# A change to a kernel

A Trainium2 kernel in raw Bass. Each change is traced through the code before it is run; then its result is given, and at the end why.

## The inputs

From the reference program:

~~~python
kernel_name = 'mk_dlrm_tower_d1_rec_r8_db43e5'
~~~

The reference program's inputs, by name, type and shape:

~~~text
r_dense_x: float32 [512, 128]
ids: int32 [512, 26]
tbl_0: float32 [1000, 128]
tbl_1: float32 [1250, 128]
tbl_2: float32 [1250, 128]
tbl_3: float32 [12500, 128]
tbl_4: float32 [1000, 128]
tbl_5: float32 [1250, 128]
tbl_6: float32 [12500, 128]
tbl_7: float32 [1000, 128]
tbl_8: float32 [125000, 128]
tbl_9: float32 [1250, 128]
tbl_10: float32 [1250, 128]
tbl_11: float32 [1000, 128]
tbl_12: float32 [1000, 128]
tbl_13: float32 [1000, 128]
tbl_14: float32 [1250, 128]
tbl_15: float32 [1000, 128]
tbl_16: float32 [12500, 128]
tbl_17: float32 [1000, 128]
tbl_18: float32 [12500, 128]
tbl_19: float32 [12500, 128]
tbl_20: float32 [1250, 128]
tbl_21: float32 [1250, 128]
tbl_22: float32 [12500, 128]
tbl_23: float32 [1000, 128]
tbl_24: float32 [1250, 128]
tbl_25: float32 [12500, 128]
W_top1: float32 [479, 512]
b_top1: float32 [512]
W_top2: float32 [512, 256]
b_top2: float32 [256]
W_top3: float32 [256, 1]
~~~

## The kernel

This version passes the check below.

~~~python
from contextlib import ExitStack
import numpy as np
import concourse.bass as bass
from concourse import mybir
P = 128
B = 512
D = 128
N_FIELDS = 26
N_SLOTS = 27
N1, N2 = 512, 256
TILES = B // P
Q = 4
G = P // Q
PAD = 32
ONEHOT = [0, 4, 7, 11, 1, 12, 13, 15, 17, 23]
FIELD_ROWS = [1250 if f == 1 else 1000 for f in ONEHOT]
CHUNKS = [-(-n // P) for n in FIELD_ROWS]
MAX_CHUNKS = max(CHUNKS)
GATHERED = [f for f in range(N_FIELDS) if f not in ONEHOT]
NG = len(GATHERED)
NO = len(ONEHOT)
SLOT_FIELD = [N_FIELDS] + GATHERED + ONEHOT
BANKS = [range(n, n + 4) for n in range(1, NG + 1, 4)]
LAST_BANKS = BANKS[:-1] + [range(NG - 3, NG), range(NG, NG + 1)]
BANK_SLOTS = [BANKS] * (TILES - 1) + [LAST_BANKS]
TR_BEFORE = [sum(len(banks) for banks in BANK_SLOTS[:t]) for t in range(TILES + 1)]
TR_OUT = [[sum((len(banks) + 1 - p) // 2 for banks in BANK_SLOTS[:t]) for t in range(TILES + 1)] for p in (0, 1)]
DVE_CHUNKS = {8: ((0, 1), (2,), (3, 4)), 10: ((0, 1, 2), (3,), (4, 5))}
SHARED_COLS = {8: 192, 10: 368}
DVE_PARTS = 4
SPREAD_AT = (0, 32)
SPREAD_ROWS = SPREAD_AT[1] + NO
WARM_UP = (4, 10)
WEIGHTS_AFTER = 9
TABLES = 2
WEIGHTS = 6 * 16
REST = 4
NJ = N_SLOTS - 1
SET_G = 8
HALF = Q // 2
SETS = G // SET_G
GRAM_BANKS = 3
RECTS = [(1, 2)] + [(j, 3) for j in range(3, N_SLOTS, 3)]
NC = 3
def shared(o):
    return sum(len(cs) for cs in DVE_CHUNKS[CHUNKS[o]])
def act_cols(o):
    return (CHUNKS[o] - shared(o)) * B - SHARED_COLS[CHUNKS[o]]
def rest_pieces(o):
    at = [CHUNKS[o] * r // REST for r in range(REST + 1)]
    return [slice(at[r], at[r + 1]) for r in range(REST)]
def rect_at(r):
    return sum(nj * (j0 + nj - 1) for j0, nj in RECTS[:r])
N_PACKED = rect_at(len(RECTS))
assert N_PACKED <= NC * P
ACT_RECTS_EARLY = [8, 7, 6]
ACT_RECTS_LATE = [5, 4]
LAST_CHUNKS = (2, 1, 0)
assert rect_at(7) <= 2 * P and rect_at(5) <= P and rect_at(6) >= P
EARLY_J = RECTS[6][0] - 1
ALU = mybir.AluOpType
ACT = mybir.ActivationFunctionType
F32 = mybir.dt.float32
F16 = mybir.dt.float16
F32R = mybir.dt.float32r
BF16 = mybir.dt.bfloat16
I32 = mybir.dt.int32
def tower(nc, dense, ids, ids_by_field, tables, w1_pairs, w1_dense, b1, w2, b2, w3, out):
    with ExitStack() as ctx:
        def sb(name, shape, dt=F32):
            return ctx.enter_context(nc.sbuf_tensor(name, shape, dt))
        def psum(name, shape):
            return ctx.enter_context(nc.psum_tensor(name, shape, F32))
        def sem(name):
            return ctx.enter_context(nc.semaphore(name))
        ids_sb = sb("ids_sb", [P, TILES, N_FIELDS], I32)
        dense_sb = sb("dense_sb", [P, TILES, D])
        rows = sb("rows", [P, TILES, NG, D])
        xt = sb("xt", [P, TILES, P, PAD])
        dense_t = sb("dense_t", [P, TILES, P])
        gram_sb = sb("gram_sb", [P, NJ, G])
        pairs = sb("pairs", [P, NJ, PAD])
        packed = sb("packed", [P, NC * P])
        pairs_t = sb("pairs_t", [P, NC, P])
        h1 = sb("h1", [P, N1 // P, P])
        h2 = sb("h2", [P, N2 // P, P])
        y_sb = sb("y_sb", [P, TILES])
        w1p_sb = sb("w1p_sb", [P, NC, N1])
        w1d_sb = sb("w1d_sb", [P, N1])
        w2_sb = sb("w2_sb", [P, N1 // P, N2])
        w3_sb = sb("w3_sb", [P, N2 // P])
        b1_sb = sb("b1_sb", [P, N1 // P])
        b2_sb = sb("b2_sb", [P, N2 // P])
        ident = sb("ident", [P, P])
        zeros = sb("zeros", [P, B], BF16)
        row_of = sb("row_of", [P, MAX_CHUNKS], I32)
        field_of = sb("field_of", [P, NO], I32)
        row_f = sb("row_f", [P, MAX_CHUNKS])
        row_neg = sb("row_neg", [P, MAX_CHUNKS])
        field_ids = sb("field_ids", [NO, B], I32)
        field_ids16 = sb("field_ids16", [P, B], F16)
        ids_again = sb("ids_again", [SPREAD_ROWS, B], F16)
        select = sb("select", [P, NO, P], F16)
        select_again = sb("select_again", [SPREAD_ROWS, NO, P], F16)
        onehot = sb("onehot", [P, 2, MAX_CHUNKS, B], F32R)
        table = sb("table", [P, TABLES, MAX_CHUNKS, D])
        high = sb("high", [P, 2, MAX_CHUNKS, D], F32R)
        low = sb("low", [P, 2, MAX_CHUNKS, D], F32R)
        def four(bank):
            return bank[:].rearrange("d (s p) -> d s p", s=4)
        tr_ps = [psum(f"tr_ps{i}", [P, 4, P]) for i in range(2)]
        gram_ps = [psum(f"gram_ps{i}", [P, 512]) for i in range(GRAM_BANKS)]
        act_ps = psum("act_ps", [P, 512])
        dve_ps = psum("dve_ps", [P, 512])
        top_ps = psum("top_ps", [P, 4, P])
        pick_ps = gram_ps[1:]
        ids_ps_dve = [dve_ps, gram_ps[0]]
        ids_ps_act = [act_ps[:], top_ps[:].rearrange("p c n -> p (c n)")]
        first_tr = [tr_ps[0], tr_ps[1], four(act_ps), four(gram_ps[0])]
        dense_ps = four(dve_ps)
        h1_ps = [act_ps[:, 0:P], act_ps[:, P:2 * P], dve_ps[:, 0:P], dve_ps[:, P:2 * P]]
        h1_ps_last = [act_ps[:, 0:P], tr_ps[1][:, 0, :], dve_ps[:, 0:P], tr_ps[0][:, 0, :]]
        back_ps_last = [gram_ps[2][:, 0:P], gram_ps[1][:, 0:P], gram_ps[0][:, 0:P]]
        h2_ps = [top_ps[:, 0, :], top_ps[:, 1, :]]
        h2_ps_last = [act_ps[:, 0:P], dve_ps[:, 0:P]]
        y_ps = top_ps[:, 2, 0:1]
        ids_in = sem("ids_in")
        dense_in = sem("dense_in")
        weights_in = sem("weights_in")
        field_ids_in = sem("field_ids_in")
        table_in = [sem(f"table_in{i}") for i in range(TABLES)]
        gathered = [[sem(f"gathered{t}_{n}") for n in range(len(BANK_SLOTS[t]))] for t in range(TILES)]
        zeros_ready = sem("zeros_ready")
        ident_zero = sem("ident_zero")
        ident_ready = sem("ident_ready")
        row_ready = sem("row_ready")
        pad_zero = sem("pad_zero")
        row_f_ready = sem("row_f_ready")
        row_neg_ready = sem("row_neg_ready")
        select_ready = sem("select_ready")
        ids16_zero = sem("ids16_zero")
        ids16_ready = sem("ids16_ready")
        spread_again = sem("spread_again")
        ids_spread = sem("ids_spread")
        distance_ready = sem("distance_ready")
        high_ready = sem("high_ready")
        onehot_dve = sem("onehot_dve")
        onehot_act = sem("onehot_act")
        low_ready = sem("low_ready")
        pick_done = sem("pick_done")
        pick_out = sem("pick_out")
        dense_ready = sem("dense_ready")
        dense_out = sem("dense_out")
        tr_ready = sem("tr_ready")
        tr_out_dve = sem("tr_out_dve")
        tr_out_act = sem("tr_out_act")
        gram_ready = sem("gram_ready")
        gram_out_dve = sem("gram_out_dve")
        gram_out_act = sem("gram_out_act")
        pairs_ready = sem("pairs_ready")
        packed_dve = sem("packed_dve")
        packed_act = sem("packed_act")
        last_packed_act = sem("last_packed_act")
        last_back_ready = sem("last_back_ready")
        last_back_out = [sem(f"last_back_out{c}") for c in range(NC)]
        back_ready = sem("back_ready")
        back_out_dve = sem("back_out_dve")
        back_out_act = sem("back_out_act")
        h1_ready = sem("h1_ready")
        h1_out_dve = sem("h1_out_dve")
        h1_out_act = sem("h1_out_act")
        h2_ready = sem("h2_ready")
        h2_out_dve = sem("h2_out_dve")
        h2_out_act = sem("h2_out_act")
        y_ready = sem("y_ready")
        y_out = sem("y_out")
        stored = sem("stored")
        block = ctx.enter_context(nc.Block())
        def gram_block(s, q):
            return gram_sb[PAD * q:PAD * q + NJ, :, s * SET_G:(s + 1) * SET_G]
        def gram_block_ps(t, s, q):
            v = gram_ps[(t * SETS + s) % GRAM_BANKS][PAD * q:PAD * q + NJ, 0:SET_G * HALF * NJ]
            v = v.rearrange("i (g n) -> i g n", g=SET_G)
            r = q % HALF
            return v[:, :, r * NJ:(r + 1) * NJ].rearrange("i g j -> i j g")
        def group_order(bank, w):
            return bank[:, 0:w, :].rearrange("d s (q g) -> d g q s", q=Q)
        def tr_bank(t, n):
            return first_tr[n] if t == 0 else tr_ps[n % 2]
        def on_dve(t, n):
            return n in (0, 3) if t == 0 else n % 2 == 0
        def tile_slots(t, n):
            slots = BANK_SLOTS[t][n]
            return xt[:, t, :, slots[0]:slots[-1] + 1].rearrange("d (g q) s -> d g q s", q=Q)
        def rect(r):
            j0, nj = RECTS[r]
            ni = j0 + nj - 1
            to = packed[:, rect_at(r):rect_at(r) + nj * ni].rearrange("p (j i) -> p j i", j=nj)
            return to, pairs[:, j0 - 1:j0 - 1 + nj, 0:ni]
        @block.sync
        def _(sp):
            sp.dma_start(ids_sb[:], ids.rearrange("(p t) f -> p t f", t=TILES)).then_inc(ids_in, 16)
            for o, f in enumerate(ONEHOT):
                if o == TABLES:
                    sp.wait_ge(select_ready, 1)
                    sp.dma_start(select_again[SPREAD_AT[1]:SPREAD_ROWS], select[0:NO]).then_inc(spread_again, 16)
                    sp.wait_ge(ids16_ready, 1)
                    sp.dma_start(ids_again[SPREAD_AT[1]:SPREAD_ROWS], field_ids16[0:NO]).then_inc(spread_again, 16)
                if o >= TABLES:
                    sp.wait_ge(low_ready, REST * (o - TABLES + 1))
                sp.dma_start(table[:, o % TABLES, 0:CHUNKS[o]], tables[f].rearrange("(p c) d -> p c d", c=CHUNKS[o])
                             ).then_inc(table_in[o % TABLES], 16)
                if o == TABLES - 1:
                    sp.dma_start(dense_sb[:], dense.rearrange("(p t) d -> p t d", t=TILES)).then_inc(dense_in, 16)
                if o == WEIGHTS_AFTER:
                    sp.dma_start(w1p_sb[:], w1_pairs).then_inc(weights_in, 16)
                    sp.dma_start(w1d_sb[:], w1_dense).then_inc(weights_in, 16)
                    sp.dma_start(w2_sb[:], w2.rearrange("(c k) n -> k c n", k=P)).then_inc(weights_in, 16)
                    sp.dma_start(w3_sb[:], w3).then_inc(weights_in, 16)
                    sp.dma_start(b1_sb[:], b1).then_inc(weights_in, 16)
                    sp.dma_start(b2_sb[:], b2).then_inc(weights_in, 16)
            sp.wait_ge(y_out, TILES)
            sp.dma_start(out.rearrange("(p t) o -> p (t o)", t=TILES), y_sb[:]).then_inc(stored, 16)
            sp.wait_ge(stored, 16)
        @block.gpsimd
        def _(pool):
            pool.memset(ident[:], 0.0).then_inc(ident_zero, 1)
            pool.iota(field_of[:], pattern=[[1, NO]], base=0, channel_multiplier=0).then_inc(row_ready, 1)
            pool.iota(row_of[:], pattern=[[P, MAX_CHUNKS]], base=0, channel_multiplier=1).then_inc(row_ready, 1)
            pool.wait_ge(ident_zero, 1)
            pool.affine_select(out=ident[:], in_=ident[:], compare_op=ALU.not_equal, fill=1.0, base=0,
                               pattern=[[-1, P]], channel_multiplier=1).then_inc(ident_ready, 1)
            pool.wait_ge(ids_in, 16)
            for t in range(TILES):
                for n in range(len(BANK_SLOTS[t])):
                    for s in BANK_SLOTS[t][n]:
                        f = SLOT_FIELD[s]
                        pool.indirect_dma_start(rows[:, t, s - 1, :], None, tables[f],
                                                bass.IndirectOffsetOnAxis(ids_sb[:, t, f:f + 1], 0)
                                                ).then_inc(gathered[t][n], 16)
        @block.scalar
        def _(act):
            act.dma_start(field_ids[:], ids_by_field).then_inc(field_ids_in, 16)
            def picked(o):
                act.wait_ge(pick_done, o + 1)
                act.activation(xt[:, :, :, NG + 1 + o], pick_ps[o % 2][:].rearrange("d (t p) -> d t p", t=TILES),
                               ACT.Copy).then_inc(pick_out, 1)
            def transposed(t, banks):
                for n in banks:
                    if not on_dve(t, n):
                        act.wait_ge(tr_ready, TR_BEFORE[t] + n + 1)
                        act.activation(tile_slots(t, n), group_order(tr_bank(t, n), len(BANK_SLOTS[t][n])), ACT.Copy
                                       ).then_inc(tr_out_act, 1)
            def gram(t, sets=range(SETS)):
                for s in sets:
                    act.wait_ge(gram_ready, t * SETS + (s + 1))
                    for q in (0, 1):
                        last = act.activation(gram_block(s, q), gram_block_ps(t, s, q), ACT.Copy)
                    last.then_inc(gram_out_act, 1)
            def back(n):
                act.wait_ge(back_ready, n)
                act.activation(pairs_t[:, 0:NC - 1, :].rearrange("k c p -> k (c p)"), gram_ps[0][:, 0:(NC - 1) * P],
                               ACT.Copy).then_inc(back_out_act, 1)
            def back_first():
                act.wait_ge(back_ready, 1)
                act.activation(pairs_t[:], top_ps[:, 0:NC, :], ACT.Copy).then_inc(back_out_act, 1)
            def back_last(c, n):
                act.wait_ge(last_back_ready, n)
                act.activation(pairs_t[:, c, :], back_ps_last[c], ACT.Copy).then_inc(last_back_out[c], 1)
            def first_layer(n):
                act.wait_ge(h1_ready, n * (N1 // P) - (1 if n == TILES - 1 else 2))
                for m in (0, 1):
                    act.activation(h1[:, m, :], h1_ps[m], ACT.Relu, bias=b1_sb[:, m:m + 1]).then_inc(h1_out_act, 1)
            def second_layer(n):
                act.wait_ge(h2_ready, n)
                for m in (0, 1):
                    last = act.activation(h2[:, m, :], h2_ps[m], ACT.Relu, bias=b2_sb[:, m:m + 1])
                last.then_inc(h2_out_act, 1)
            def third_layer(n):
                act.wait_ge(y_ready, n)
                act.activation(y_sb[:, n - 1:n], y_ps, ACT.Copy).then_inc(y_out, 1)
            def pack(n):
                act.wait_ge(pairs_ready, 2 * n)
                for r in ACT_RECTS_EARLY:
                    act.activation(*rect(r), ACT.Copy)
                act.wait_ge(pairs_ready, 2 * n + 1)
                for r in ACT_RECTS_LATE:
                    last = act.activation(*rect(r), ACT.Copy)
                last.then_inc(packed_act, 1)
            def act_part(o, c):
                cols = SHARED_COLS[CHUNKS[o]]
                return (0, cols) if c == shared(o) else ((c - shared(o)) * B - cols, 0)
            def onehots(o):
                part = onehot[:, o % 2].rearrange("k c b -> k (c b)")[:, CHUNKS[o] * B - act_cols(o):CHUNKS[o] * B]
                act.wait_ge(ids_spread, o + 1)
                if o >= 2:
                    act.wait_ge(pick_done, o - 1)
                for c in range(shared(o), CHUNKS[o]):
                    at, cols = act_part(o, c)
                    last = act.activation(part[:, at:at + B - cols], ids_ps_act[o % 2][:, cols:], ACT.Abs,
                                          bias=row_neg[:, c:c + 1])
                last.then_inc(distance_ready, 1)
                act.wait_ge(table_in[o % TABLES], 16 * (o // TABLES + 1))
                act.activation(high[:, o % 2, 0:CHUNKS[o]], table[:, o % TABLES, 0:CHUNKS[o]], ACT.Copy).then_inc(high_ready, 1)
                act.wait_ge(distance_ready, o + 1)
                act.activation(part, part.bitcast(F32), ACT.Relu, scale=-1.0, bias=1.0).then_inc(onehot_act, 1)
            act.wait_ge(row_f_ready, 1)
            act.activation(row_neg[:], row_f[:], ACT.Copy, scale=-1.0).then_inc(row_neg_ready, 1)
            act.wait_ge(zeros_ready, 1)
            act.activation(xt[:, 2, :, N_SLOTS:PAD], zeros[:, 0:1].rearrange("d (p s) -> d p s", p=1
                                                                           ).to_broadcast([P, P, PAD - N_SLOTS]), ACT.Copy
                           ).then_inc(pad_zero, 1)
            act.wait_ge(row_neg_ready, 1)
            for o in range(NO):
                onehots(o)
                if o >= 1:
                    picked(o - 1)
            transposed(0, (1, 2))
            picked(NO - 1)
            transposed(1, (1,))
            act.wait_ge(pairs_ready, 1)
            gram(0)
            transposed(1, (3,))
            pack(1)
            gram(1, range(SETS - 1))
            back_first()
            gram(1, (SETS - 1,))
            transposed(2, (1,))
            act.wait_ge(weights_in, WEIGHTS)
            pack(2)
            first_layer(1)
            second_layer(1)
            back(2)
            transposed(2, (3,))
            third_layer(1)
            first_layer(2)
            gram(2)
            pack(3)
            transposed(3, (1,))
            second_layer(2)
            back(3)
            third_layer(2)
            transposed(3, (3,))
            first_layer(3)
            gram(3)
            act.wait_ge(pairs_ready, 2 * TILES)
            for r in ACT_RECTS_EARLY:
                last = act.activation(*rect(r), ACT.Copy)
                if r == 7:
                    last.then_inc(last_packed_act, 1)
            back_last(2, 1)
            act.wait_ge(pairs_ready, 2 * TILES + 1)
            for r in ACT_RECTS_LATE:
                act.activation(*rect(r), ACT.Copy).then_inc(last_packed_act, 1)
            back_last(0, 3)
            second_layer(TILES - 1)
            for k, m in enumerate((0, 1)):
                act.wait_ge(h1_ready, (TILES - 1) * (N1 // P) + 2 * k + 1)
                act.activation(h1[:, m, :], h1_ps_last[m], ACT.Relu, bias=b1_sb[:, m:m + 1]).then_inc(h1_out_act, 1)
            third_layer(TILES - 1)
            act.wait_ge(h2_ready, TILES)
            act.activation(h2[:, 0, :], h2_ps_last[0], ACT.Relu, bias=b2_sb[:, 0:1]).then_inc(h2_out_act, 1)
            third_layer(TILES)
        @block.vector
        def _(dve):
            dve.memset(zeros[:], 0.0).then_inc(zeros_ready, 1)
            dve.wait_ge(row_ready, 2)
            dve.tensor_copy(row_f[:], row_of[:]).then_inc(row_f_ready, 1)
            dve.wait_ge(row_f_ready, 1)
            dve.tensor_scalar(select[:], field_of[:].rearrange("k (o p) -> k o p", p=1
                                                               ).to_broadcast([P, NO, P]),
                              row_f[:, 0:1], None, ALU.is_equal).then_inc(select_ready, 1)
            dve.memset(field_ids16[:], 0.0).then_inc(ids16_zero, 1)
            dve.wait_ge(field_ids_in, 16)
            dve.wait_ge(ids16_zero, 1)
            dve.tensor_copy(field_ids16[0:NO], field_ids[:]).then_inc(ids16_ready, 1)
            for t in (0, 1):
                dve.memset(xt[:, t, :, N_SLOTS:PAD], 0.0).then_inc(pad_zero, 1)
            def transposed(t, banks):
                for n in banks:
                    if on_dve(t, n):
                        dve.wait_ge(tr_ready, TR_BEFORE[t] + n + 1)
                        dve.tensor_copy(tile_slots(t, n), group_order(tr_bank(t, n), len(BANK_SLOTS[t][n]))
                                        ).then_inc(tr_out_dve, 1)
            def whole_chunks(o, part):
                cs = DVE_CHUNKS[CHUNKS[o]][part]
                shape = [P, len(cs), B]
                dve.tensor_tensor(onehot[:, o % 2, cs[0]:cs[-1] + 1],
                                  ids_ps_dve[o % 2][:].rearrange("k (c b) -> k c b", c=1).to_broadcast(shape),
                                  row_f[:, cs[0]:cs[-1] + 1].rearrange("k (c b) -> k c b", b=1).to_broadcast(shape),
                                  ALU.is_equal).then_inc(onehot_dve, 1)
            def shared_chunk(o):
                c, cols = shared(o), SHARED_COLS[CHUNKS[o]]
                dve.tensor_scalar(onehot[:, o % 2, c, 0:cols], ids_ps_dve[o % 2][:, 0:cols], row_f[:, c:c + 1], None,
                                  ALU.is_equal).then_inc(onehot_dve, 1)
            def rest(o, r):
                b, piece = o % 2, rest_pieces(o)[r]
                dve.tensor_tensor(low[:, b, piece], table[:, o % TABLES, piece], high[:, b, piece].bitcast(F32),
                                  ALU.subtract).then_inc(low_ready, 1)
            dve.wait_ge(ids_spread, 1)
            whole_chunks(0, 0)
            shared_chunk(0)
            whole_chunks(0, 1)
            whole_chunks(0, 2)
            for o in range(NO - 1):
                dve.wait_ge(high_ready, o + 1)
                rest(o, 0)
                dve.wait_ge(ids_spread, o + 2)
                if o >= 1:
                    dve.wait_ge(pick_done, o)
                whole_chunks(o + 1, 0)
                rest(o, 1)
                shared_chunk(o + 1)
                rest(o, 2)
                whole_chunks(o + 1, 1)
                rest(o, 3)
                whole_chunks(o + 1, 2)
            dve.wait_ge(high_ready, NO)
            for r in range(REST):
                rest(NO - 1, r)
            def gram(t, sets=range(SETS)):
                for s in sets:
                    dve.wait_ge(gram_ready, t * SETS + (s + 1))
                    for q in (2, 3):
                        last = dve.tensor_copy(gram_block(s, q), gram_block_ps(t, s, q))
                    last.then_inc(gram_out_dve, 1)
            def squares(n):
                dve.wait_ge(gram_out_act, n * SETS)
                dve.wait_ge(gram_out_dve, n * SETS)
                if n > 1:
                    dve.wait_ge(packed_act, n - 1)
                for j in (slice(EARLY_J, NJ), slice(0, EARLY_J)):
                    dve.transpose(pairs[:, j].rearrange("p j i -> p (j i)"), gram_sb[:, j].rearrange("p j g -> p (j g)")
                                  ).then_inc(pairs_ready, 1)
            def pack(n):
                dve.wait_ge(pairs_ready, 2 * n + 1)
                for r in range(len(RECTS)):
                    if r not in ACT_RECTS_EARLY + ACT_RECTS_LATE:
                        last = dve.tensor_copy(*rect(r))
                last.then_inc(packed_dve, 1)
            def back(n):
                dve.wait_ge(back_ready, n)
                dve.tensor_copy(pairs_t[:, NC - 1, :], gram_ps[1][:, 0:P]).then_inc(back_out_dve, 1)
            def first_layer(n):
                dve.wait_ge(h1_ready, n * (N1 // P))
                for m in (2, 3):
                    dve.tensor_scalar(h1[:, m, :], h1_ps[m], b1_sb[:, m:m + 1], 0.0, ALU.add, ALU.max
                                      ).then_inc(h1_out_dve, 1)
            transposed(0, (0,))
            dve.wait_ge(dense_ready, 1)
            dve.tensor_copy(xt[:, :, :, 0].rearrange("d t (g q) -> d t g q", q=Q),
                            dense_ps.rearrange("d t (q g) -> d t g q", q=Q)).then_inc(dense_out, 1)
            dve.memset(xt[:, 3, :, N_SLOTS:PAD], 0.0).then_inc(pad_zero, 1)
            transposed(0, (3,))
            dve.tensor_copy(dense_t[:], dense_ps).then_inc(dense_out, 1)
            dve.memset(packed[:, N_PACKED:], 0.0)
            dve.memset(gram_sb[:], 0.0).then_inc(pairs_ready, 1)
            transposed(1, (0,))
            dve.wait_ge(pairs_ready, 1)
            gram(0)
            transposed(1, (2,))
            squares(1)
            pack(1)
            gram(1)
            transposed(2, (0,))
            squares(2)
            pack(2)
            dve.wait_ge(weights_in, WEIGHTS)
            first_layer(1)
            transposed(2, (2,))
            back(2)
            first_layer(2)
            gram(2)
            squares(3)
            pack(3)
            transposed(3, (0,))
            back(3)
            transposed(3, (2, 4))
            first_layer(3)
            gram(3)
            squares(TILES)
            pack(TILES)
            dve.wait_ge(last_back_ready, 2)
            dve.tensor_copy(pairs_t[:, 1, :], back_ps_last[1]).then_inc(last_back_out[1], 1)
            for k, m in enumerate((2, 3)):
                dve.wait_ge(h1_ready, (TILES - 1) * (N1 // P) + 2 * k + 2)
                dve.tensor_scalar(h1[:, m, :], h1_ps_last[m], b1_sb[:, m:m + 1], 0.0, ALU.add, ALU.max
                                  ).then_inc(h1_out_dve, 1)
            dve.wait_ge(h2_ready, TILES + 1)
            dve.tensor_scalar(h2[:, 1, :], h2_ps_last[1], b2_sb[:, 1:2], 0.0, ALU.add, ALU.max
                              ).then_inc(h2_out_dve, 1)
        @block.tensor
        def _(pe):
            def spread_first(o):
                for ps in (ids_ps_dve[o % 2], ids_ps_act[o % 2]):
                    last = pe.matmul(ps[:], select[:, o, :], field_ids16[:], start=True, stop=True)
                last.then_inc(ids_spread, 1)
            def spread(o):
                pe.matmul(ids_ps_dve[o % 2][:], select[0:NO, o, :], field_ids16[0:NO, :], start=True, stop=True)
                again = slice(SPREAD_AT[1], SPREAD_ROWS)
                pe.matmul(ids_ps_act[o % 2], select_again[again, o, :], ids_again[again, :], start=True, stop=True
                          ).then_inc(ids_spread, 1)
            def pick_high(o):
                b = o % 2
                if o >= 2:
                    pe.wait_ge(pick_out, o - 1)
                pe.wait_ge(high_ready, o + 1)
                for c in range(CHUNKS[o]):
                    if c == 0:
                        pe.wait_ge(onehot_dve, DVE_PARTS * o + 1)
                    elif c == DVE_CHUNKS[CHUNKS[o]][1][0]:
                        pe.wait_ge(onehot_dve, DVE_PARTS * o + 3)
                    elif c == DVE_CHUNKS[CHUNKS[o]][2][0]:
                        pe.wait_ge(onehot_dve, DVE_PARTS * o + 4)
                    elif c == shared(o):
                        pe.wait_ge(onehot_act, o + 1)
                    pe.matmul(pick_ps[b][:], high[:, b, c, :], onehot[:, b, c, :], start=(c == 0), stop=False)
            def pick_low(o):
                b = o % 2
                for r, piece in enumerate(rest_pieces(o)):
                    pe.wait_ge(low_ready, REST * o + r + 1)
                    for c in range(piece.start, piece.stop):
                        last = pe.matmul(pick_ps[b][:], low[:, b, c, :], onehot[:, b, c, :], start=False,
                                         stop=(c == CHUNKS[o] - 1))
                last.then_inc(pick_done, 1)
            def transposes(t, banks):
                for n in banks:
                    slots = BANK_SLOTS[t][n]
                    pe.wait_ge(gathered[t][n], 16 * len(slots))
                    if t:
                        pe.wait_ge((tr_out_dve, tr_out_act)[n % 2], TR_OUT[n % 2][t] + n // 2)
                    for s in slots:
                        last = pe.transpose(tr_bank(t, n)[:, s - slots[0], :], rows[:, t, s - 1, :], ident[:])
                    last.then_inc(tr_ready, 1)
            def gram(t, sets=range(SETS)):
                pe.wait_ge(tr_out_dve, TR_OUT[0][t + 1])
                pe.wait_ge(tr_out_act, TR_OUT[1][t + 1])
                for s in sets:
                    n = t * SETS + s
                    if n >= GRAM_BANKS:
                        pe.wait_ge(gram_out_act, n - GRAM_BANKS + 1)
                        pe.wait_ge(gram_out_dve, n - GRAM_BANKS + 1)
                    for k in range(SET_G):
                        g = s * SET_G + k
                        for h in range(Q // HALF):
                            pair = xt[:, t, Q * g + HALF * h:Q * g + HALF * (h + 1), :]
                            weights = pair.rearrange("d q i -> d (q i)")[:, 0:(HALF - 1) * PAD + NJ]
                            at = h * HALF * PAD
                            last = pe.matmul(gram_ps[n % GRAM_BANKS][at:at + (HALF - 1) * PAD + NJ,
                                                                     k * HALF * NJ:(k + 1) * HALF * NJ],
                                             weights, pair[:, :, 1:N_SLOTS], start=True, stop=True)
                    last.then_inc(gram_ready, 1)
            def dense_part(t, parts=range(N1 // P)):
                ps = h1_banks(t)
                for m in parts:
                    if t:
                        pe.wait_ge((h1_out_act, h1_out_dve)[m // 2], 2 * t)
                    pe.matmul(ps[m], w1d_sb[:, m * P:(m + 1) * P], dense_t[:, t, :],
                              start=(m % 2 == 0 or t == TILES - 1), stop=False, skip_group_check=True)
            def back(t):
                pe.wait_ge(gram_out_act, (t + 1) * SETS)
                pe.wait_ge(gram_out_dve, (t + 1) * SETS)
                pe.wait_ge(packed_act, t + 1)
                pe.wait_ge(packed_dve, t + 1)
                for c in range(NC):
                    last = pe.transpose(gram_ps[0][:, c * P:(c + 1) * P] if c < NC - 1 else gram_ps[1][:, 0:P],
                                        packed[:, c * P:(c + 1) * P], ident[:])
                last.then_inc(back_ready, 1)
            def back_first():
                pe.wait_ge(packed_act, 1)
                pe.wait_ge(packed_dve, 1)
                for c in range(NC):
                    last = pe.transpose(top_ps[:, c, :], packed[:, c * P:(c + 1) * P], ident[:])
                last.then_inc(back_ready, 1)
            def back_last(c):
                if c == 2:
                    pe.wait_ge(last_packed_act, 1)
                elif c == 1:
                    pe.wait_ge(last_packed_act, 2)
                else:
                    pe.wait_ge(last_packed_act, 3)
                    pe.wait_ge(packed_dve, TILES)
                pe.transpose(back_ps_last[c], packed[:, c * P:(c + 1) * P], ident[:]).then_inc(last_back_ready, 1)
            def first_layer_last(c, last):
                pe.wait_ge(last_back_out[c], 1)
                for m in (0, 2, 1, 3):
                    made = pe.matmul(h1_ps_last[m], w1p_sb[:, c, m * P:(m + 1) * P], pairs_t[:, c, :],
                                     start=False, stop=last, skip_group_check=True)
                    if last:
                        made.then_inc(h1_ready, 1)
            def h1_banks(t):
                return h1_ps_last if t == TILES - 1 else h1_ps
            def first_layer(t, parts):
                pe.wait_ge(back_out_act, t + 1)
                if t:
                    pe.wait_ge(back_out_dve, t)
                for m in parts:
                    for c in range(NC):
                        last = pe.matmul(h1_banks(t)[m], w1p_sb[:, c, m * P:(m + 1) * P], pairs_t[:, c, :],
                                         start=False, stop=(c == NC - 1), skip_group_check=True)
                    last.then_inc(h1_ready, 1)
            def second_layer(t, parts=range(N2 // P)):
                if t:
                    pe.wait_ge(y_out, t)
                pe.wait_ge(h1_out_act, 2 * t + 2)
                pe.wait_ge(h1_out_dve, 2 * t + 2)
                for m in parts:
                    for c in range(N1 // P):
                        last = pe.matmul(h2_ps[m], w2_sb[:, c, m * P:(m + 1) * P], h1[:, c, :],
                                         start=(c == 0), stop=(c == N1 // P - 1))
                    if m == N2 // P - 1:
                        last.then_inc(h2_ready, 1)
            def second_layer_last(t):
                pe.wait_ge(h1_out_act, 2 * t + 1)
                pe.wait_ge(h1_out_dve, 2 * t + 1)
                for c, m in ((0, 0), (0, 1), (2, 0), (2, 1), (1, 0), (3, 0), (1, 1), (3, 1)):
                    if c % 2 and m == 0:
                        pe.wait_ge((h1_out_act, h1_out_dve)[c // 2], 2 * t + 2)
                    last = pe.matmul(h2_ps_last[m], w2_sb[:, c, m * P:(m + 1) * P], h1[:, c, :],
                                     start=(c == 0), stop=(c == 3))
                    if c == 3:
                        last.then_inc(h2_ready, 1)
            def third_layer(t):
                pe.wait_ge(h2_out_act, t + 1)
                if t:
                    pe.wait_ge(y_out, t)
                for c in range(N2 // P):
                    if t == TILES - 1 and c == 1:
                        pe.wait_ge(h2_out_dve, 1)
                    last = pe.matmul(y_ps, h2[:, c, :], w3_sb[:, c:c + 1], start=(c == 0),
                                     stop=(c == N2 // P - 1))
                last.then_inc(y_ready, 1)
            pe.wait_ge(zeros_ready, 1)
            for _ in range(WARM_UP[0]):
                pe.matmul(tr_ps[1][:].rearrange("p s n -> p (s n)"), zeros[:, 0:P], zeros[:], start=True, stop=True)
            pe.wait_ge(select_ready, 1)
            pe.wait_ge(ids16_ready, 1)
            spread_first(0)
            for _ in range(WARM_UP[1]):
                pe.matmul(tr_ps[1][:].rearrange("p s n -> p (s n)"), zeros[:, 0:P], zeros[:], start=True, stop=True)
            spread_first(1)
            for o in range(NO):
                pick_high(o)
                if o + 2 < NO:
                    if o == 0:
                        pe.wait_ge(spread_again, 2 * 16)
                    spread(o + 2)
                if o == NO - 2:
                    pe.wait_ge(ident_ready, 1)
                    pe.wait_ge(dense_in, 16)
                    for t in range(TILES):
                        last = pe.transpose(dense_ps[:, t, :], dense_sb[:, t, :], ident[:])
                    last.then_inc(dense_ready, 1)
                if o == NO - 1:
                    transposes(0, (3,))
                pick_low(o)
                if o == NO - 2:
                    transposes(0, (0, 1, 2))
            transposes(1, (0, 1))
            pe.wait_ge(pad_zero, TILES)
            pe.wait_ge(pick_out, NO)
            pe.wait_ge(dense_out, 1)
            gram(0)
            transposes(1, (2, 3))
            pe.wait_ge(weights_in, WEIGHTS)
            pe.wait_ge(dense_out, 2)
            dense_part(0)
            gram(1, range(SETS - 1))
            back_first()
            gram(1, (SETS - 1,))
            transposes(2, (0, 1))
            first_layer(0, range(N1 // P))
            transposes(2, (2,))
            dense_part(1)
            second_layer(0)
            back(1)
            transposes(2, (3,))
            third_layer(0)
            first_layer(1, range(N1 // P))
            gram(2)
            transposes(3, (0, 1))
            dense_part(2)
            second_layer(1)
            back(2)
            third_layer(1)
            first_layer(2, (0, 2))
            transposes(3, (2, 3))
            first_layer(2, (1,))
            transposes(3, (4,))
            first_layer(2, (3,))
            gram(3)
            dense_part(3, (0, 2, 1, 3))
            second_layer(2, (0,))
            back_last(2)
            second_layer(2, (1,))
            back_last(1)
            back_last(0)
            for c in LAST_CHUNKS:
                first_layer_last(c, c == LAST_CHUNKS[-1])
            third_layer(2)
            second_layer_last(3)
            third_layer(3)
def pair_row(i, j):
    a, b = sorted((SLOT_FIELD[i], SLOT_FIELD[j]))
    return a * (2 * N_SLOTS - a - 1) // 2 + (b - a - 1)
def kernel(**inputs):
    import concourse.bacc as bacc
    from concourse.bass_utils import run_bass_kernel_spmd as run
    a = {k: np.ascontiguousarray(v) for k, v in inputs.items()}
    w1 = a["W_top1"]
    n_pairs = N_SLOTS * (N_SLOTS - 1) // 2
    w1_pairs = np.zeros((P, NC, N1), w1.dtype)
    for r, (j0, nj) in enumerate(RECTS):
        for j in range(j0, j0 + nj):
            for i in range(j):
                c, k = divmod(rect_at(r) + (j - j0) * (j0 + nj - 1) + i, P)
                w1_pairs[k, c] = w1[pair_row(i, j)]
    laid = {
        "dense": a["r_dense_x"],
        "ids": a["ids"],
        "ids_by_field": np.ascontiguousarray(
            a["ids"].reshape(Q, G, TILES, N_FIELDS).transpose(3, 2, 1, 0).reshape(N_FIELDS, B)[ONEHOT]),
        "w1_pairs": w1_pairs,
        "w1_dense": np.ascontiguousarray(w1[n_pairs:]),
        "b1": np.ascontiguousarray(a["b_top1"].reshape(N1 // P, P).T),
        "w2": a["W_top2"],
        "b2": np.ascontiguousarray(a["b_top2"].reshape(N2 // P, P).T),
        "w3": np.ascontiguousarray(a["W_top3"].reshape(N2 // P, P).T),
    }
    for f in range(N_FIELDS):
        laid[f"table{f}"] = a[f"tbl_{f}"]
    for o, f in enumerate(ONEHOT):
        rows = np.zeros((CHUNKS[o] * P, D), a[f"tbl_{f}"].dtype)
        rows[0:len(a[f"tbl_{f}"])] = a[f"tbl_{f}"]
        laid[f"table{f}"] = np.ascontiguousarray(rows.reshape(CHUNKS[o], P, D).transpose(1, 0, 2)).reshape(CHUNKS[o] * P, D)
    nc = bacc.Bacc("TRN2", target_bir_lowering=False, num_devices=1)
    ap = {k: nc.dram_tensor(k, v.shape, mybir.dt.from_np(v.dtype), kind="ExternalInput").ap() for k, v in laid.items()}
    out = nc.dram_tensor("y", (B, 1), F32, kind="ExternalOutput").ap()
    tower(nc, ap["dense"], ap["ids"], ap["ids_by_field"], [ap[f"table{f}"] for f in range(N_FIELDS)],
          ap["w1_pairs"], ap["w1_dense"], ap["b1"], ap["w2"], ap["b2"], ap["w3"], out)
    return run(nc, [laid], core_ids=[0]).results[0]["y"]
~~~

## The check

Each version is built for the chip and then run in the instruction-level simulator with its race detector on. The run must end, and the outputs must be finite and agree with the reference within bounds. A version can fail by a data race, a semaphore race, a deadlock, NaN or inf, wrong values, a read of memory that it has not written, or a refusal by the build. The simulator fills memory that was never written with NaN and refuses most reads of bytes that still belong to an earlier tile.

## Change 1, to the kernel above

~~~diff
--- before.py
+++ after.py
@@ -31,6 +31,7 @@
 SPREAD_AT = (0, 32)
 SPREAD_ROWS = SPREAD_AT[1] + NO
 WARM_UP = (4, 10)
+FIRST_TR_AT = 5
 WEIGHTS_AFTER = 9
 TABLES = 2
 WEIGHTS = 6 * 16
@@ -134,14 +135,16 @@
         ident_zero = sem("ident_zero")
         ident_ready = sem("ident_ready")
         row_ready = sem("row_ready")
-        pad_zero = sem("pad_zero")
+        pad_dve = sem("pad_dve")
+        pad_act = sem("pad_act")
         row_f_ready = sem("row_f_ready")
         row_neg_ready = sem("row_neg_ready")
         select_ready = sem("select_ready")
         ids16_zero = sem("ids16_zero")
         ids16_ready = sem("ids16_ready")
         spread_again = sem("spread_again")
-        ids_spread = sem("ids_spread")
+        ids_spread_dve = sem("ids_spread_dve")
+        ids_spread_act = sem("ids_spread_act")
         distance_ready = sem("distance_ready")
         high_ready = sem("high_ready")
         onehot_dve = sem("onehot_dve")
@@ -149,8 +152,10 @@
         low_ready = sem("low_ready")
         pick_done = sem("pick_done")
         pick_out = sem("pick_out")
+        last_pick_out = sem("last_pick_out")
         dense_ready = sem("dense_ready")
         dense_out = sem("dense_out")
+        dense_t_out = sem("dense_t_out")
         tr_ready = sem("tr_ready")
         tr_out_dve = sem("tr_out_dve")
         tr_out_act = sem("tr_out_act")
@@ -245,6 +250,11 @@
                 act.wait_ge(pick_done, o + 1)
                 act.activation(xt[:, :, :, NG + 1 + o], pick_ps[o % 2][:].rearrange("d (t p) -> d t p", t=TILES),
                                ACT.Copy).then_inc(pick_out, 1)
+            def picked_last():
+                act.wait_ge(pick_done, NO)
+                for tiles, to in ((slice(0, 1), last_pick_out), (slice(1, TILES), pick_out)):
+                    act.activation(xt[:, tiles, :, NG + NO], pick_ps[(NO - 1) % 2][:].rearrange("d (t p) -> d t p", t=TILES)[:, tiles],
+                                   ACT.Copy).then_inc(to, 1)
             def transposed(t, banks):
                 for n in banks:
                     if not on_dve(t, n):
@@ -292,7 +302,7 @@
                 return (0, cols) if c == shared(o) else ((c - shared(o)) * B - cols, 0)
             def onehots(o):
                 part = onehot[:, o % 2].rearrange("k c b -> k (c b)")[:, CHUNKS[o] * B - act_cols(o):CHUNKS[o] * B]
-                act.wait_ge(ids_spread, o + 1)
+                act.wait_ge(ids_spread_act, o + 1)
                 if o >= 2:
                     act.wait_ge(pick_done, o - 1)
                 for c in range(shared(o), CHUNKS[o]):
@@ -307,28 +317,32 @@
             act.wait_ge(row_f_ready, 1)
             act.activation(row_neg[:], row_f[:], ACT.Copy, scale=-1.0).then_inc(row_neg_ready, 1)
             act.wait_ge(zeros_ready, 1)
-            act.activation(xt[:, 2, :, N_SLOTS:PAD], zeros[:, 0:1].rearrange("d (p s) -> d p s", p=1
-                                                                           ).to_broadcast([P, P, PAD - N_SLOTS]), ACT.Copy
-                           ).then_inc(pad_zero, 1)
+            for t in (2, 3):
+                act.activation(xt[:, t, :, N_SLOTS:PAD], zeros[:, 0:1].rearrange("d (p s) -> d p s", p=1
+                                                                               ).to_broadcast([P, P, PAD - N_SLOTS]), ACT.Copy
+                               ).then_inc(pad_act, 1)
             act.wait_ge(row_neg_ready, 1)
             for o in range(NO):
                 onehots(o)
                 if o >= 1:
                     picked(o - 1)
             transposed(0, (1, 2))
-            picked(NO - 1)
+            act.wait_ge(dense_out, 1)
+            act.activation(dense_t[:], dense_ps, ACT.Copy).then_inc(dense_t_out, 1)
+            picked_last()
             transposed(1, (1,))
             act.wait_ge(pairs_ready, 1)
             gram(0)
             transposed(1, (3,))
             pack(1)
-            gram(1, range(SETS - 1))
+            gram(1, (0, 1))
             back_first()
-            gram(1, (SETS - 1,))
+            gram(1, (2,))
+            act.wait_ge(weights_in, WEIGHTS)
+            first_layer(1)
+            gram(1, (3,))
             transposed(2, (1,))
-            act.wait_ge(weights_in, WEIGHTS)
             pack(2)
-            first_layer(1)
             second_layer(1)
             back(2)
             transposed(2, (3,))
@@ -374,8 +388,7 @@
             dve.wait_ge(field_ids_in, 16)
             dve.wait_ge(ids16_zero, 1)
             dve.tensor_copy(field_ids16[0:NO], field_ids[:]).then_inc(ids16_ready, 1)
-            for t in (0, 1):
-                dve.memset(xt[:, t, :, N_SLOTS:PAD], 0.0).then_inc(pad_zero, 1)
+            dve.memset(xt[:, 0, :, N_SLOTS:PAD], 0.0).then_inc(pad_dve, 1)
             def transposed(t, banks):
                 for n in banks:
                     if on_dve(t, n):
@@ -397,7 +410,7 @@
                 b, piece = o % 2, rest_pieces(o)[r]
                 dve.tensor_tensor(low[:, b, piece], table[:, o % TABLES, piece], high[:, b, piece].bitcast(F32),
                                   ALU.subtract).then_inc(low_ready, 1)
-            dve.wait_ge(ids_spread, 1)
+            dve.wait_ge(ids_spread_dve, 1)
             whole_chunks(0, 0)
             shared_chunk(0)
             whole_chunks(0, 1)
@@ -405,7 +418,7 @@
             for o in range(NO - 1):
                 dve.wait_ge(high_ready, o + 1)
                 rest(o, 0)
-                dve.wait_ge(ids_spread, o + 2)
+                dve.wait_ge(ids_spread_dve, o + 2)
                 if o >= 1:
                     dve.wait_ge(pick_done, o)
                 whole_chunks(o + 1, 0)
@@ -450,9 +463,8 @@
             dve.wait_ge(dense_ready, 1)
             dve.tensor_copy(xt[:, :, :, 0].rearrange("d t (g q) -> d t g q", q=Q),
                             dense_ps.rearrange("d t (q g) -> d t g q", q=Q)).then_inc(dense_out, 1)
-            dve.memset(xt[:, 3, :, N_SLOTS:PAD], 0.0).then_inc(pad_zero, 1)
             transposed(0, (3,))
-            dve.tensor_copy(dense_t[:], dense_ps).then_inc(dense_out, 1)
+            dve.memset(xt[:, 1, :, N_SLOTS:PAD], 0.0).then_inc(pad_dve, 1)
             dve.memset(packed[:, N_PACKED:], 0.0)
             dve.memset(gram_sb[:], 0.0).then_inc(pairs_ready, 1)
             transposed(1, (0,))
@@ -461,12 +473,13 @@
             transposed(1, (2,))
             squares(1)
             pack(1)
-            gram(1)
+            gram(1, (0, 1, 2))
+            dve.wait_ge(weights_in, WEIGHTS)
+            first_layer(1)
+            gram(1, (3,))
             transposed(2, (0,))
             squares(2)
             pack(2)
-            dve.wait_ge(weights_in, WEIGHTS)
-            first_layer(1)
             transposed(2, (2,))
             back(2)
             first_layer(2)
@@ -492,14 +505,14 @@
         @block.tensor
         def _(pe):
             def spread_first(o):
-                for ps in (ids_ps_dve[o % 2], ids_ps_act[o % 2]):
-                    last = pe.matmul(ps[:], select[:, o, :], field_ids16[:], start=True, stop=True)
-                last.then_inc(ids_spread, 1)
+                for ps, spread_to in ((ids_ps_dve[o % 2], ids_spread_dve), (ids_ps_act[o % 2], ids_spread_act)):
+                    pe.matmul(ps[:], select[:, o, :], field_ids16[:], start=True, stop=True).then_inc(spread_to, 1)
             def spread(o):
-                pe.matmul(ids_ps_dve[o % 2][:], select[0:NO, o, :], field_ids16[0:NO, :], start=True, stop=True)
+                pe.matmul(ids_ps_dve[o % 2][:], select[0:NO, o, :], field_ids16[0:NO, :], start=True, stop=True
+                          ).then_inc(ids_spread_dve, 1)
                 again = slice(SPREAD_AT[1], SPREAD_ROWS)
                 pe.matmul(ids_ps_act[o % 2], select_again[again, o, :], ids_again[again, :], start=True, stop=True
-                          ).then_inc(ids_spread, 1)
+                          ).then_inc(ids_spread_act, 1)
             def pick_high(o):
                 b = o % 2
                 if o >= 2:
@@ -645,8 +658,11 @@
                     if o == 0:
                         pe.wait_ge(spread_again, 2 * 16)
                     spread(o + 2)
+                if o == FIRST_TR_AT:
+                    pe.wait_ge(ident_ready, 1)
+                if o in (FIRST_TR_AT, FIRST_TR_AT + 1):
+                    transposes(0, (o - FIRST_TR_AT,))
                 if o == NO - 2:
-                    pe.wait_ge(ident_ready, 1)
                     pe.wait_ge(dense_in, 16)
                     for t in range(TILES):
                         last = pe.transpose(dense_ps[:, t, :], dense_sb[:, t, :], ident[:])
@@ -655,21 +671,26 @@
                     transposes(0, (3,))
                 pick_low(o)
                 if o == NO - 2:
-                    transposes(0, (0, 1, 2))
+                    transposes(0, (2,))
             transposes(1, (0, 1))
-            pe.wait_ge(pad_zero, TILES)
+            pe.wait_ge(pad_dve, 1)
+            pe.wait_ge(pick_out, NO - 1)
+            pe.wait_ge(last_pick_out, 1)
+            pe.wait_ge(dense_out, 1)
+            gram(0, (0, 1))
             pe.wait_ge(pick_out, NO)
-            pe.wait_ge(dense_out, 1)
-            gram(0)
+            gram(0, (2, 3))
             transposes(1, (2, 3))
+            pe.wait_ge(pad_dve, 2)
+            gram(1, (0, 1))
             pe.wait_ge(weights_in, WEIGHTS)
-            pe.wait_ge(dense_out, 2)
+            pe.wait_ge(dense_t_out, 1)
             dense_part(0)
-            gram(1, range(SETS - 1))
             back_first()
-            gram(1, (SETS - 1,))
+            gram(1, (2,))
+            first_layer(0, range(N1 // P))
+            gram(1, (3,))
             transposes(2, (0, 1))
-            first_layer(0, range(N1 // P))
             transposes(2, (2,))
             dense_part(1)
             second_layer(0)
@@ -677,17 +698,20 @@
             transposes(2, (3,))
             third_layer(0)
             first_layer(1, range(N1 // P))
+            pe.wait_ge(pad_act, 1)
             gram(2)
             transposes(3, (0, 1))
             dense_part(2)
             second_layer(1)
             back(2)
+            transposes(3, (2,))
             third_layer(1)
             first_layer(2, (0, 2))
-            transposes(3, (2, 3))
+            transposes(3, (3,))
             first_layer(2, (1,))
             transposes(3, (4,))
             first_layer(2, (3,))
+            pe.wait_ge(pad_act, 2)
             gram(3)
             dense_part(3, (0, 2, 1, 3))
             second_layer(2, (0,))
~~~

### Trace

1. Hunks in order.
- `FIRST_TR_AT = 5` is a new constant.
- `pad_zero` splits into `pad_dve` and `pad_act`, and `ids_spread` into `ids_spread_dve` and `ids_spread_act`. `last_pick_out` and `dense_t_out` are added.
- `picked_last()` copies the last pick in two parts (tile 0, tiles 1 to 3).
- ACT zeroes the pads of tiles 2 and 3. ACT, not DVE, now copies `dense_ps` to `dense_t`.
- ACT and DVE take `first_layer(1)` between sets 2 and 3 of `gram(1)`.
- DVE zeroes tile 0's pad early and tile 1's after `transposed(0, (3,))`.
- PE: each spread matmul increments its own semaphore. Tile 0's banks 0 and 1 are transposed at o=5 and o=6. `gram(0)` and `gram(1)` are split, `first_layer(0)` sits between sets 2 and 3, and `transposes(3, (2,))` moves before `third_layer(1)`.

2. Constants. Banks per tile are 4, 4, 4, 5. `TR_BEFORE` = 0, 4, 8, 12, 17. `TR_OUT[0]` = 0, 2, 4, 6, 9 and `TR_OUT[1]` = 0, 2, 4, 6, 8. Gram set n = 4t+s uses `gram_ps[n % 3]`. `pick_ps[0]` is `gram_ps[1]` and `pick_ps[1]` is `gram_ps[2]`.

3. Spread split. Could DVE start while PE is still writing? With `ids_spread_dve` at 1, DVE reads `dve_ps` while PE writes `act_ps`; for odd o the pair is `gram_ps[0]` and `top_ps`. These are different banks. PE matmuls complete in program order, as the Trainium skill states for the tensor engine, so the counts climb in order. Overwriting: `spread(o + 2)` follows `pick_high(o)`, which has waited `onehot_dve` 4o+4 and `onehot_act` o+1, so both readers are finished. At o=0 that is 4 and 1; at o=7 it is 32 and 8.

4. Does DVE lose some ordering it had through the shared semaphore? Its writes to `onehot` are held by `pick_done` o, and `low` for o is covered by the wait of the iteration before. Neither rests on `ids_spread`.

5. Early transposes. At o=5 PE waits `ident_ready`, then `gathered[0][0]` at 64, and writes `tr_ps[0]`; at o=6 it writes `tr_ps[1]`, touched before only by PE warm-up. The open pick group lies in `gram_ps[1]` or `gram_ps[2]`, so no `has_written` bit of it is cleared. Pool's gathers wait only for `ids_in`, so there is no cycle. `tr_ready` still rises in order 0, 1, 2, 3. Bank 2 goes to `act_ps` after o=8, whose `onehot_act` 9 has been waited for; bank 3 goes to `gram_ps[0]` after `pick_high(9)`, with `onehot_dve` 40.

6. `dense_t` on ACT. Could ACT and DVE read `dve_ps` at once? `act.wait_ge(dense_out, 1)` places ACT after DVE's copy has completed, and DVE had waited `dense_ready`, which also covers PE's write. The next writer of that bank is `dense_part(0)`, part m=2, behind `pe.wait_ge(dense_t_out, 1)`. That wait also protects the read of `dense_t`. An ACT copy from PSUM to SBUF is legal. Progress: ACT gets here after `tr_ready` 3, and DVE needs only `tr_ready` 1 and `dense_ready`.

7. `picked_last`. Column `NG + NO` = 26 is the same as `NG + 1 + 9`; shapes are [128,1,128] and [128,3,128] on both sides. `pick_out` reaches 9 through `picked(8)` and 10 with the second copy. Can gram sets 0 and 1 start while ACT still reads `gram_ps[2]`? They use `gram_ps[0]` and `gram_ps[1]`. The former was read by DVE's `transposed(0, (3,))`, covered by `tr_out_dve` 2; the latter by `picked(8)`, covered by `pick_out` 9. Set 2 hits `gram_ps[2]` only after `pick_out` 10. Tile 0's column 26 is covered by `last_pick_out`, while ACT's second copy writes tiles 1 to 3, which these sets do not read.

8. Pads. The gram weights span 58 elements, pad columns 27 to 31 of the first q included. Tile 0 needs `pad_dve` 1, waited for before `gram(0)`; tile 1 needs 2, waited for before `gram(1, (0, 1))`. Tile 2 needs `pad_act` 1 before `gram(2)`, tile 3 needs 2 before `gram(3)`. Each semaphore has one engine behind it, and the skill calls ACT and DVE strict FIFO. ACT's source `zeros` is behind `zeros_ready`. No tile is left without a pad writer.

9. `gram(1)` on PE. Set n=4 waits gram outputs ≥2, n=5 ≥3, n=6 ≥4, n=7 ≥5. After n=5 comes `dense_part(0)`, then `back_first`, which needs `packed_act` 1 and `packed_dve` 1; both packs precede ACT's and DVE's `gram(1)`. n=6 needs 4, already given by tile 0. `first_layer(0)` needs `back_out_act` 1: ACT takes `gram(1, (0, 1))` and then `back_first()`, so it arrives. n=7 needs 5, given by each engine's first set of tile 1, earlier than its `first_layer(1)`. No cycle.

10. `first_layer(1)` readers. ACT waits `h1_ready` 2 and reads `act_ps` while PE fills m=2, 3 in `dve_ps`; DVE waits 4. `dense_part(1)` waits `h1_out_act` 2 and `h1_out_dve` 2 before reusing the banks. Between `dense_part(0)` and `first_layer(0)` PE writes only `top_ps` and `gram_ps[0]`, so the bits stay set and the sums add. `h1` has no earlier reader. The biases are behind `weights_in` 96 on both engines, and that DMA waits for nothing in this stretch.

11. Does DVE's `pack(2)` overwrite `packed` before PE's `back_first` has read it? DVE has waited `gram_ready` 7, and n=6 follows `back_first` on PE. ACT has `back_ready` 1. `squares(2)` has gram outputs at 8 and `packed_act` 1. `gram_sb` of tile 1 is written by ACT only after `pairs_ready` 3 in `pack(1)`, so `squares(1)` is over.

12. Tile 2 and tile 3 transposes. `transposes(2, (2,))` needs `tr_out_dve` 5, from `transposed(2, (0,))`, which follows DVE's `gram(1, (3,))`; PE issued that set earlier. `transposes(3, (2,))` needs `tr_out_dve` 7, from `transposed(3, (0,))`, right after `pack(3)`, for which `back(2)` on PE has already waited. It does not need `third_layer(1)`. `tr_ready` order for tile 3 stays 0 to 4.

13. Weighing. No count misses, no bank and quadrant has two engines at once, and SBUF does not grow. The riskiest new access is the gram matmul of tile 0 beside ACT's split last pick; `pe.wait_ge(pick_out, NO)` before `gram(0, (2, 3))` closes it. Next is the ACT read of `dve_ps`, closed by `dense_out` 1 and `dense_t_out` 1. The forecast is a pass.

Verdict before the run: it passes the check (chance of passing: 93 in 100).

### Result

The version passed the check. It also gave the right result on a Trainium2 chip.

## Why change 1 passed

A near version failed with a data race:

~~~text
PsumBankConflict: PSUM bank conflict (core 0): PE WRITE(gram_ps2) and the earlier Activation READ(gram_ps2) both use PSUM bank 4, partitions 0-31, and nothing orders them: the earlier instruction is Activation instruction #69 and engine PE is only synchronized with Activation instructions through #68.
Prior Instruction I-411 : ACT Activation out=[dt.float32@xt_set+4122:[[16384, 128], [32, 384]]] in=[dt.float32@gram_ps2_set+128:[[512, 128], [1, 384]], 0, 1, 0] func=ActivationFunctionType.Copy  update:S[pick_out]++1
[cut]
~~~

From that version to this one:

~~~diff
--- before.py
+++ after.py
@@ -678,7 +678,8 @@
             pe.wait_ge(last_pick_out, 1)
             pe.wait_ge(dense_out, 1)
-            gram(0)
+            gram(0, (0, 1))
+            pe.wait_ge(pick_out, NO)
+            gram(0, (2, 3))
             transposes(1, (2, 3))
-            pe.wait_ge(pick_out, NO)
             pe.wait_ge(pad_dve, 2)
             gram(1, (0, 1))
~~~

`picked_last()` reads `gram_ps[2]` twice, since `pick_ps[1]` is that bank. The tile 0 copy increments `last_pick_out`; the copy of tiles 1 to 3 increments `pick_out` to 10. Gram set n uses `gram_ps[n % 3]`, so sets 0 and 1 write `gram_ps[0]` and `gram_ps[1]`. They are covered by the tile 0 bank 3 readout and by `pick_out` 9. Set 2 is the first to overwrite `gram_ps[2]`, and `pe.wait_ge(pick_out, NO)` ahead of `gram(0, (2, 3))` orders it after the second copy.

The near version ran `gram(0)` whole and put that wait after `transposes(1, (2, 3))`. Its message names the second copy: the input starts at `gram_ps2_set+128` with 384 columns, the output at `xt_set+4122`, which is 4096 + 26 (tile 1, column 26), with `update:S[pick_out]++1`. PE was synchronized only through #68, likely the tile 0 copy behind `last_pick_out`. The PE write is likely set 2.

The rule is the message's: two engines on one PSUM bank and quadrant need an order. The Trainium skill's PSUM page agrees and calls the overlap a hardware error. Waiting for tile 0's data protects what the matmul reads; the bank it writes needs the later wait.

The trace in hindsight. The forecast was right, and step 7 decided it: "Set 2 hits `gram_ps[2]` only after `pick_out` 10" is the line on which the near version failed. Step 13 also named that wait as the riskiest place. Recounted: 9 and 10 for `pick_out`, waits of 2, 3, 4 and 5 for sets 4 to 7, `TR_OUT[0]` = 0, 2, 4, 6, 9, `onehot_dve` 40 after o=9, and the 58-element weight span all hold. The passing run and the chip result agree with the handovers closed in steps 6, 8 and 10. No step rested on left-out lines.

To carry over. When the last copy out of a PSUM bank is split so that matmuls can start on its first part, map each matmul set to the bank it writes. Check that the first set reusing the copied bank waits for the last part, not only for the data it reads.
